# A change to a kernel

A Trainium2 kernel in raw Bass. Each change is traced through the code before it is run; then its result is given, and at the end why.

## The inputs

From the reference program:

~~~python
kernel_name = 'mk_recurrent_d2_jaxref_r8_1112e0'
~~~

The reference program's inputs, by name, type and shape:

~~~text
L0_attn_x: float32 [16, 256, 128]
L0_attn_W_qkv: float32 [384, 128]
L0_attn_W_out: float32 [128, 128]
L0_attn_b_out: float32 [128]
L0_ffn_gate_w: float32 [128, 8]
L0_ffn_w1: float32 [8, 128, 64]
L0_ffn_b1: float32 [8, 64]
L0_ffn_w2: float32 [8, 64, 128]
L0_ffn_b2: float32 [8, 128]
L1_attn_theta_K: float32 [128, 128]
L1_attn_theta_V: float32 [128, 128]
L1_attn_theta_Q: float32 [128, 128]
L1_attn_W0: float32 [128, 128]
L1_attn_b0: float32 [128]
L1_ffn_Wg: float32 [128, 8]
L1_ffn_W1: float32 [8, 128, 512]
L1_ffn_b1: float32 [8, 512]
L1_ffn_W2: float32 [8, 512, 128]
L1_ffn_b2: float32 [8, 128]
~~~

## The kernel

This version passes the check below. Parts that the changes do not touch are left out, as marked.

~~~python
from contextlib import ExitStack
import concourse.bass as bass
from concourse import mybir
F32 = mybir.dt.float32
BF16 = mybir.dt.bfloat16
I32 = mybir.dt.int32
U32 = mybir.dt.uint32
ALU = mybir.AluOpType
ACT = mybir.ActivationFunctionType
AX = mybir.AxisListType
P = 128
LN_EPS = 1e-5
ATT_EPS = 1e-6
NORM_EPS = 1e-9
LR = 0.01
RSQRT_SEED = 0x5F3759DF
EXP_FLOOR = -87.0
HUGE = float(1 << 60)
TILES = 4
LEVELS = 7
BASE = 16
FIRST = BASE.bit_length() - 1
BLOCKS = P // BASE
DIAG = BASE * (BASE + 1)
TILE_ROOM = BLOCKS * BASE * (P + 1)
NEWTON = 3
HALVES = 2
UNIT = HALVES * P
RING = 4
ROW = P + 2
COL_ID, COL_W = P, P + 1
CHOICES = 2
ENDS = ((0, 1), (1, 3), (3, 5), (5, 7), (7, 8))
ENDS_PE = (3, 4)
STORES = (0, 1, 2, 5, 6, 3, 4, 7)
YBUFS = 4
SLOT = P // TILES
PARTS = 3
XBUFS = 5
HALF = P // 2
GATES_LAG = 2
FIRST_IDLE = 12
IDLE = 2
WIDE = (0, 1, 6, 7)
FIRST_X = 2
ROOTS_TO = {0: 1, 1: 3, 3: 8}
ORDER = (
# ... lines 48 to 96 left out
def two_block_kernel(nc, x, W_qkv, W_out, b_out, gate_w, w1_0, b1_0, w2_0, b2_0,
                     theta_K, theta_V, theta_Q, W0, b0, Wg, W1, b1, W2, b2, out):
    seqs, seq_len, D = x.shape
    E = gate_w.shape[1]
    HID0 = E * w1_0.shape[2]
    F = W1.shape[2]
    assert D == P and seq_len == 2 * P
    n_tiles = seqs * seq_len // P
    groups = n_tiles // TILES
    J0 = HID0 // P
    JF = F // P
    HT = E * JF
    tokens = n_tiles * P
    REGION = tokens + UNIT
    MIN_UNITS = 3
    FIRST_UNITS = 1
    FIRST_ALL = FIRST_UNITS * E
    FILLINGS = 2 + RING
    GROUP_SENDS = 16 * CHOICES * TILES
    GW = TILES * P
    RATE = 2.0 * LR / D
    x_rows = x.rearrange("s (h p) d -> p (s h) d", p=P)
    out_rows = out.rearrange("s (h p) d -> p (s h) d", p=P)
    routed = nc.dram_tensor("routed", (E * REGION, ROW), F32, kind="Internal").ap()
    results = nc.dram_tensor("results", (CHOICES * tokens + (FILLINGS + YBUFS) * UNIT, D), F32, kind="Internal").ap()
    n_room = nc.dram_tensor("n_room", (TILES, TILE_ROOM), F32, kind="Internal").ap()
    inv_room = nc.dram_tensor("inv_room", (2, TILES, TILE_ROOM), F32, kind="Internal").ap()
    def whole_rows(room):
        return room[..., 0:P * P]
    def diagonal_blocks(room):
        return (room.rearrange("t (b x) -> (t b) x", b=BLOCKS)[:, 0:BASE * P]
                .rearrange("n (r c) -> n r c", c=P)[:, :, 0:BASE])
    ctx = ExitStack()
    with ctx:
        def sb(name, shape, dt=F32):
            return ctx.enter_context(nc.sbuf_tensor(name, shape, dt))
        def banks(name):
            return ctx.enter_context(nc.psum_tensor(name, [P, 2, 512], F32))
        def sem(name):
            return ctx.enter_context(nc.semaphore(name))
        x_all = sb("x_all", [P, n_tiles, D])
        w1_all = sb("w1_all", [P, E, F])
# ... lines 139 to 160 left out
        ident = sb("ident", [P, P])
# ... lines 162 to 165 left out
        before = sb("before", [P, P], BF16)
        ones_b = sb("ones_b", [P, P], BF16)
        region0 = sb("region0", [P, E])
# ... lines 169 to 190 left out
        GT = 2 * TILES
# ... lines 192 to 212 left out
        filled = sb("filled", [P, E])
        send = [sb(f"send{i}", [P, CHOICES, TILES, ROW]) for i in range(2)]
        cnt_f = sb("cnt_f", [1, E])
        cnt_i = sb("cnt_i", [1, E], I32)
        units_i = sb("units_i", [1, E], I32)
        bound_f = sb("bound_f", [1, E + 1])
        table = sb("table", [1, 2 * E + 2], I32)
        kT = sb("kT", [P, GW])
        qT = sb("qT", [P, GW])
        nT = [sb(f"nT_{i}", [P, TILES, P]) for i in range(2)]
        qkT = [sb(f"qkT_{i}", [P, TILES, P]) for i in range(2)]
        crossT = [sb(f"crossT_{i}", [P, TILES, P]) for i in range(2)]
        inv = [sb(f"inv_{i}", [P, 2, TILES, P]) for i in range(2)]
        xinvT, xinv = ([m[:, k, :, :] for m in inv] for k in range(2))
# ... lines 227 to 240 left out
        y_to = sb("y_to", [P, YBUFS, HALVES], U32)
        spare = sb("spare", [P, YBUFS, HALVES], I32)
        silu_first = sb("silu_first", [P, 1])
        y_wt = sb("y_wt", [P, HALVES])
        def mix1(first, end):
            return w1_all[:, first:end, :].rearrange("p g (t d) -> p (g t) d", d=D)
        res_lower = [w1_all[:, g, :].rearrange("p (a d) -> p a d", d=D) for g in range(groups - 1)] + [nT[0][:, :, :]]
        res_higher = [w2_all[:, g * TILES:(g + 1) * TILES, :] for g in range(groups)]
        psA, psB, psC, psD = (banks(n) for n in ("psA", "psB", "psC", "psD"))
        def rank_bank(g):
            return (psC[:, 1, GW - (TILES + 1) * E:GW] if g == groups - 1 else psA[:, 1, P:P + (TILES + 1) * E])
        def sum_ps_of(g):
            return (psD, psA, psB, psC)[g // 2][:, g % 2, :]
        def tiles(ps, n=TILES):
            return ps.rearrange("p (t d) -> p t d", d=P)[:, 0:n, :]
        def pairs(ps):
            return ps[:, :, :].rearrange("p b (t d) -> p b t d", t=2)
        def by_pair(m):
            return m.rearrange("p (b t) d -> p b t d", b=2)
# ... lines 260 to 274 left out
        dve_order = sem("dve_order")
        apart = sem("apart")
        table_ready = sem("table_ready")
        fill_in = sem("fill_in")
        prefilled = sem("prefilled")
        inv_zeroed = sem("inv_zeroed")
        n_out = sem("n_out")
        n_base_in = sem("n_base_in")
        inv_out = sem("inv_out")
        inv_in = sem("inv_in")
        all_landed = sem("all_landed")
        lower_in = [sem(f"lower_in{g}") for g in range(groups)]
        res_in = [sem(f"res_in{g}") for g in range(groups)]
        S = {n: sem(n) for n in (
            "roots0_ready", "roots1_ready", "xn0_ready", "xt0_ps", "xt0_ready", "v0_ps", "v0_ready", "lg0_read", "k0_ps", "k0_ready", "q0_ps",
            "q0_ready", "d_ready", "th_ready", "tanh_ready", "sel0_ready", "selb_ready", "tok_ready", "weights_ready",
            "kv0_ps", "kv0_ready", "selT_ps", "selT_ready", "att_ps", "z0_ready", "s0_raw", "s0_ready",
            "hid0_ps", "hg0_ready", "y0_ps", "gg0_ready", "silu0_ready", "x1_ready", "xn1_ready",
# ... lines 293 to 307 left out
            "hid_ps",
            "gelu_ready",
            "h1_free",
            "yb_ready",
            "yw_ready",
            *(f"y_sent{i}" for i in range(YBUFS)),
            "out_ps",
            "y_landed",
            "sum_ps", "mix_ready", "silu1_ready", "x2_ready", "x3_ps", "x3_ready", "x_out",
        )}
        SEEDED = {"y_landed": YBUFS, "unit_in": 1, "ring_free": RING, "h1_free": JF,
                  "gelu_ready": JF, "yw_ready": HALVES}
        def wait_on(eng, name, value):
            eng.wait_ge(S[name], value + SEEDED.get(name, 0))
        def blocks(m, lv, odd):
            return m.rearrange("p t (n a b) -> p t n a b", a=2, b=1 << lv)[:, :, :, odd, :]
        def halves(ps, lv, odd, g):
            if g in WIDE:
                return blocks(tiles(ps), lv, odd)
            return packed(ps, lv)
        def packed(ps, lv):
            return ps[:, 0:TILES * HALF].rearrange("p (t n b) -> p t n b", t=TILES, b=1 << lv)
        assert J0 == 4 and BASE == 16 and LEVELS == 7 and E == 8
        def gate_tiles(p):
            first = 0 if p < groups else TILES
            return slice(first, GT if p >= GATES_LAG else TILES)
        def first_pass(eng, work, unit_work):
            for entry in ORDER:
                g, step = entry.split(" ", 1)
                if g == "U":
                    what, *k = step.split()
                    unit_work(what, *map(int, k))
                else:
                    work(step, int(g))
        def resid_banks(g):
            return psD if g < FIRST_X else psC if g == groups - 1 else psB
        MAX_UNITS = (CHOICES * tokens) // UNIT + MIN_UNITS * E
        def unit_bounds(eng, first=0, last=E + 1):
            eng.wait_ge(table_ready, 1)
            return [eng.value_load(table[0:1, e:e + 1], min_val=FIRST_ALL, max_val=MAX_UNITS)
                    for e in range(first, last)]
        def other_units(eng, bounds, hid, out, between=lambda: None):
            for e in range(E):
                hid(bounds[e], e)
                out(bounds[e] - 1, e - 1 if e else E - 1, e)
                with eng.Fori(bounds[e] + 1, bounds[e + 1]) as u:
                    hid(u, e)
                    out(u - 1, e, e)
            between()
            out(bounds[E] - 1, E - 1, None)
        block = ctx.enter_context(nc.Block())
        @block.sync
        def _(sp):
            sp.dma_start(x_all[:, 0:TILES, :], x_rows[:, 0:TILES, :]).then_inc(x_in[0], 16)
            for n, w in ((NAT_Q, W_qkv[0:D, :]), (NAT_K, W_qkv[D:2 * D, :]),
                         (NAT_V, W_qkv[2 * D:3 * D, :]), (NAT_OUT, W_out),
# ... lines 364 to 389 left out
            def load_unit(u, row):
                wait_on(sp, "unit_in", u * 16)
                sp.sem_inc(apart, 1)
                wait_on(sp, "ring_free", u - RING + 1)
                sp.dma_start(ring[:, bass.ds(u % RING, 1), :, :].rearrange("p r a d -> p (r a) d"),
                             routed[bass.ds(row, UNIT), :].rearrange("(a p) d -> p a d", p=P)
                             ).then_inc(S["unit_in"], 16)
            def work(step, g):
# ... lines 398 to 405 left out
                elif step == "diag":
# ... lines 407 to 417 left out
                    elif g == 3:
                        sp.dma_start(b2_all[:, :, :].rearrange("p e d -> p (e d)"),
                                     b2.rearrange("(a e) d -> a (e d)", a=1).broadcast_to([P, E * D])).then_inc(w_l1, 16)
                elif step == "base":
                    if g == 0:
# ... lines 423 to 438 left out
            def unit_work(what, k=0):
                if what == "fill":
                    sp.wait_ge(table_ready, 1)
                    for e in range(E):
                        free = sp.value_load(table[0:1, E + 1 + e:E + 2 + e], min_val=e * REGION,
                                             max_val=e * REGION + tokens)
                        sp.dma_start(routed[bass.ds(free, UNIT), :].rearrange("(a p) d -> p a d", p=P),
                                     fill[:, e % 2, :, :]).then_inc(fill_in, 16)
                elif what == "load":
                    if k == 0:
                        wait_on(sp, "rows_landed", groups - 1)
                        sp.sem_inc(apart, 1)
                    load_unit(k, k % E * REGION + k // E * UNIT)
# ... lines 452 to 456 left out
            for e in range(E):
                with sp.Fori(bounds[e], bounds[e + 1]) as u:
                    load_unit(u, nc.s_assert_within((u - bounds[e] + FIRST_UNITS) * UNIT + e * REGION,
                                                    e * REGION, e * REGION + tokens))
            wait_on(sp, "unit_in", bounds[E] * 16)
            sp.sem_inc(apart, 1)
            sp.sem_inc(S["unit_in"], 2 * 16)
            def load_results(c, to, signal):
                for g in range(groups):
                    at = c * tokens + g * GW
                    sp.dma_start(to[g], results[at:at + GW, :].rearrange("(p t) d -> p t d", t=TILES)
                                 ).then_inc(signal[g], 16)
            wait_on(sp, "y_landed", bounds[E - 1])
            load_results(0, res_lower, lower_in)
            sp.wait_ge(all_landed, 1)
            load_results(1, res_higher, res_in)
            by_dve = 0
            for g in STORES:
                if g in ENDS_PE:
                    sp.wait_ge(S["x3_ready"], ENDS_PE.index(g) + 1)
                else:
                    by_dve += 1
                    sp.wait_ge(S["x2_ready"], by_dve)
                sp.dma_start(out_rows[:, g * TILES:(g + 1) * TILES, :],
                             x_all[:, g * TILES:(g + 1) * TILES, :]).then_inc(S["x_out"], 16)
            sp.wait_ge(S["x_out"], 16 * groups)
        @block.gpsimd
        def _(pool):
            done = [0]
            def ordered(ins):
                ins.then_inc(pool_order, 1)
                done[0] += 1
                pool.wait_ge(pool_order, done[0])
# ... lines 490 to 556 left out
            pool.sem_inc(S["y_landed"], SEEDED["y_landed"])
            def work(step, g):
                par = g % 2
                def ready(*names):
                    for n in names:
                        wait_on(pool, n, g + 1)
                    pool.sem_inc(apart, 1)
# ... lines 564 to 570 left out
                elif step.startswith("send"):
# ... lines 572 to 578 left out
                    for c in range(CHOICES):
                        pool.indirect_dma_start(
                            routed[:, :], bass.IndirectOffsetOnAxis(ap=slot[par][:, c, t:t + 1], axis=0),
                            send[par][:, c, t, :], None).then_inc(S["rows_sent"], 16)
            def send_results(u, buf):
                for a in range(HALVES):
                    wait_on(pool, "yw_ready", u * HALVES + a + 1)
                    pool.sem_inc(apart, 1)
                    pool.indirect_dma_start(
                        results[:, :], bass.IndirectOffsetOnAxis(ap=y_to[:, buf, a:a + 1], axis=0),
                        yw[:, buf, a, :], None).then_inc(S[f"y_sent{buf}"], 16)
                if not (isinstance(u, int) and u == 0):
                    pool.wait_ge(S[f"y_sent{(buf - 1) % YBUFS}"], (u - buf + (YBUFS if buf else 0)) * (16 * HALVES // YBUFS))
                    pool.sem_inc(S["y_landed"], 1)
            def unit_work(what, k=0):
                if what == "sent":
                    pool.wait_ge(S["rows_sent"], groups * GROUP_SENDS)
                    pool.sem_inc(S["rows_landed"], 1)
                elif what == "out":
                    send_results(k, k % YBUFS)
# ... lines 599 to 602 left out
                                         max_val=MAX_UNITS + YBUFS - 1)
            assert FIRST_ALL % YBUFS == 0
            with pool.Fori(FIRST_ALL, rounds_end, YBUFS) as u:
                for buf in range(YBUFS):
                    send_results(u + buf if buf else u, buf)
            pool.wait_ge(S[f"y_sent{YBUFS - 1}"], rounds_end * (16 * HALVES // YBUFS))
            pool.sem_inc(all_landed, 1)
        def load_small(act):
            act.dma_start(b1_nat[0:HT, :], b1.rearrange("e (j p) -> (e j) p", p=P)).then_inc(w_nat, 16)
            act.dma_start(b1_nat[HT:HT + J0, :], b1_0.rearrange("e h -> (e h)")
                          .rearrange("(j p) -> j p", p=P)).then_inc(w_nat, 16)
            act.dma_start(wv_gate0[:, D:], gate_w).then_inc(w_gates, 16)
            act.dma_start(res_gate1[:, D:], Wg).then_inc(w_gates, 16)
        @block.tensor
        def _(pe):
            mm = nc.tensor.matmul
            tr = nc.tensor.transpose
            def idle_products(n, to=psC[:, 1, 0:P]):
                for _ in range(n):
                    mm(to, ident[:, :], ident[:, :], start=True, stop=True)
# ... lines 623 to 631 left out
            tr(psD[:, 1, 3 * P:3 * P + HT + J0], b1_nat[:, :],
               ident[0:HT + J0, 0:HT + J0]).then_inc(prep_ps, 1)
            pe.sem_inc(S["h1_free"], SEEDED["h1_free"])
            def col(t):
                return slice(t * P, (t + 1) * P)
            def work(step, g):
                def ready(name, per=1, k=1):
                    wait_on(pe, name, g * per + k)
# ... lines 640 to 643 left out
                elif step == "wv":
                    pe.wait_ge(prep_sb, 1)
                    mm(psB[:, 0, 0:P], nat[:, NAT_V, :], woutT, start=True, stop=True).then_inc(prep_ps, 1)
                elif step == "weights":
                    pe.wait_ge(prep_sb, 3)
                    mm(psC[:, 0, 0:P], nat[:, NAT_TQ, :], w0T, start=True, stop=True)
                    mm(psB[:, 1, 0:P], nat[:, NAT_TK, :], w0T, start=True, stop=True).then_inc(prep_ps, 1)
                elif step == "xt0":
                    ready("xn0_ready")
# ... lines 653 to 880 left out
            def turn(u):
                pe.wait_ge(S["xu_ready"], u + 1)
                for a in range(HALVES):
                    last = tr(psB[:, 0, col(a)], xu[:, a, :], ident[:, :])
                last.then_inc(S["xuT_ps"], 1)
            def hid(u, e):
                pe.wait_ge(S["xuT_ready"], u + 1)
                for j in range(JF):
                    if j % 2 == 0:
                        wait_on(pe, "gelu_ready", (u - 1) * JF + j + 2)
                    last = mm(psA[:, j // 2, (j % 2) * UNIT:(j % 2 + 1) * UNIT],
                              w1_all[:, e, j * P:(j + 1) * P], xuT[:, :], start=True, stop=True)
                    if j % 2:
                        last.then_inc(S["hid_ps"], 1)
                turn(u + 1)
            def out(u, f, e):
                wait_on(pe, "yw_ready", u * HALVES)
                if e is None:
                    for a in range(HALVES):
                        for k in range(JF):
                            if a == 0:
                                wait_on(pe, "gelu_ready", u * JF + k + 1)
                            last = mm(psC[:, a, 0:D], h1T[:, k, a * P:(a + 1) * P],
                                      w2_all[:, f * JF + k, :], start=(k == 0), stop=(k == JF - 1))
                            if a == HALVES - 1:
                                last.then_inc(S["h1_free"], 1)
                        if a == 0:
                            last.then_inc(S["out_ps"], 1)
                    return
                for k in range(JF):
                    wait_on(pe, "gelu_ready", u * JF + k + 1)
                    for a in range(HALVES):
                        last = mm(psC[:, a, 0:D], h1T[:, k, a * P:(a + 1) * P],
                                  w2_all[:, f * JF + k, :], start=(k == 0), stop=(k == JF - 1))
                        if a == 0 and k == JF - 1:
                            last.then_inc(S["out_ps"], 1)
                    last.then_inc(S["h1_free"], 1)
            def first_out(u):
                wait_on(pe, "yw_ready", u * HALVES)
                for a in range(HALVES):
                    for k in range(JF):
                        if a == 0:
                            wait_on(pe, "gelu_ready", u * JF + k + 1)
                        last = mm(psB[:, 1, col(a)], h1T[:, k, a * P:(a + 1) * P],
                                  w2_all[:, u % E * JF + k, :], start=(k == 0), stop=(k == JF - 1))
                        if a == HALVES - 1:
                            last.then_inc(S["h1_free"], 1)
                    if a == 0:
                        last.then_inc(S["out_ps"], 1)
            def unit_work(what, k=0):
                if what == "first":
                    pe.wait_ge(w_l1, 16 * 3)
                    wait_on(pe, "s0_raw", groups)
                    wait_on(pe, "gg0_ready", groups)
                    wait_on(pe, "res_ready", groups - 1)
                    wait_on(pe, "lg1_read", groups - 1)
                    wait_on(pe, "rank_read", groups - 1)
                    turn(0)
                elif what == "hid":
                    load_bounds(BOUNDS_BY[k])
                    hid(k, k % E)
                elif what == "out":
                    first_out(k)
            bounds = []
            BOUNDS_BY = [min(max(2 * (k - 3), 0) + (k == FIRST_ALL - 1), E + 1) for k in range(FIRST_ALL)]
            def load_bounds(upto):
                if len(bounds) < upto:
                    bounds.extend(unit_bounds(pe, len(bounds), upto))
            first_pass(pe, work, unit_work)
            def lower(g):
                pe.wait_ge(lower_in[g], 16)
                if g == 0:
                    wait_on(pe, "s1_ready", groups)
                elif g == 4:
                    pe.wait_ge(S["xuT_ready"], bounds[E] + 1)
                elif g == 6:
                    wait_on(pe, "yw_ready", bounds[E] * HALVES)
                mm(sum_ps_of(g), ident[:, :], res_lower[g], start=True, stop=False)
            other_units(pe, bounds, hid, out, lambda: lower(0))
            for g in range(1, groups):
                lower(g)
            for g in range(groups):
                pe.wait_ge(res_in[g], 16)
                mm(sum_ps_of(g), ident[:, :], res_higher[g], start=False, stop=True).then_inc(S["sum_ps"], 1)
            for n, g in enumerate(ENDS_PE):
                pe.wait_ge(S["silu1_ready"], n + 1)
                mm(sum_ps_of(n), ident[:, :], x_all[:, g * TILES:(g + 1) * TILES, :], start=True, stop=False)
            for n, g in enumerate(ENDS_PE):
                pe.wait_ge(S["mix_ready"], g + 1)
                mm(sum_ps_of(n), ident[:, :], w1_all[:, g, :], start=False, stop=True).then_inc(S["x3_ps"], 1)
        @block.scalar
        def _(act):
            load_small(act)
            f = nc.scalar.activation
            act.sem_inc(S["gelu_ready"], SEEDED["gelu_ready"])
            def normalise(to, g, rstd, shift, first, signal):
                for t in range(TILES):
                    last = f(to[:, t, 0:D], x_all[:, g * TILES + t, :], ACT.Identity,
                             scale=rstd[:, first + t:first + t + 1], bias=shift[:, first + t:first + t + 1])
                last.then_inc(S[signal], 1)
            def work(step, g):
                par = g % 2
                def ready(name, per=1, k=1):
                    wait_on(act, name, g * per + k)
                if step == "wout":
                    act.wait_ge(prep_ps, 1)
                    f(wT[:, 0:4, :], tiles(psD[:, 0, :]), ACT.Copy).then_inc(prep_sb, 1)
                elif step == "wv":
                    act.wait_ge(prep_ps, 3)
                    f(wv_gate0[:, 0:D], psB[:, 0, 0:P], ACT.Copy).then_inc(prep_sb, 1)
                elif step == "weights":
                    f(wT[:, 4:7, :], tiles(psD[:, 1, :], 3), ACT.Copy)
                    f(b1T[:, :], psD[:, 1, 3 * P:3 * P + HT + J0], ACT.Copy).then_inc(prep_sb, 1)
                    act.wait_ge(prep_ps, 4)
                    f(m_out[:, :], psC[:, 0, 0:P], ACT.Copy).then_inc(prep_sb, 1)
                elif step == "cb0":
                    act.wait_ge(w_small, 16 * 2)
                    f(cb0[:, :], bias_rows[:, 1, :], ACT.Copy, scale=RATE).then_inc(prep_sb, 1)
                elif step == "ln0":
                    wait_on(act, "roots0_ready", 1 + sum(n <= g for n in ROOTS_TO if n))
                    if g:
                        wait_on(act, "xt0_ps", g)
                    normalise(xn, g, rstd0, shift0, g * TILES, "xn0_ready")
                elif step == "norm1":
                    ready("roots1_ready")
                    if g >= 2:
                        wait_on(act, "rows_landed", g - 1)
                    normalise(send[par][:, 0], g, rstd1, shift1, 0, "xn1_ready")
                elif step == "xt0":
                    ready("xt0_ps")
                    f(xnT0[par][:, :], psA[:, 0, :], ACT.Copy).then_inc(S["xt0_ready"], 1)
                elif step == "v":
                    ready("v0_ps")
                    f(by_pair(v0[:, :, :])[:, :, :, 0:D], pairs(psA)[:, :, :, 0:D],
                      ACT.Copy).then_inc(S["v0_ready"], 1)
                elif step == "kv":
                    ready("kv0_ps")
# ... lines 1018 to 1071 left out
                elif step == f"join{LEVELS - 1}":
                    lv = LEVELS - 1
                    ready(f"join{lv}_ps")
                    f(xinvT[par][0:HALF, :, HALF:P],
                      psD[0:HALF, 1, 0:TILES * HALF].rearrange("p (t d) -> p t d", t=TILES),
                      ACT.Copy).then_inc(S[f"xinvT{lv}_ready"], 1)
                elif step.startswith("half"):
                    lv = int(step[4:])
                    ready(f"p{lv}_ps")
                    f(blocks(pn, lv, 0), halves(psD[:, 0, :], lv, 0, g),
                      ACT.Copy).then_inc(S[f"p{lv}_ready"], 1)
                elif step == "turn":
                    ready("xt_ps")
                    f(xinv[par][0:HALF, :, 0:HALF],
                      psD[0:HALF, 0, 0:TILES * HALF].rearrange("p (t d) -> p t d", t=TILES),
                      ACT.Copy).then_inc(S[f"xinv{LEVELS - 2}_ready"], 1)
                elif step == "u1":
                    ready("u1_ps")
                    f(upd[:, 0::2, :], tiles(psD[:, 0, :], 2), ACT.Copy).then_inc(S["u1_ready"], 1)
                elif step == "u2":
                    ready("u2_ps")
                    f(upd[:, 1::2, :], tiles(psD[:, 0, :], 2), ACT.Copy).then_inc(S["u2_ready"], 1)
            def turned(u):
                act.wait_ge(S["xuT_ps"], u + 1)
                f(xuT[:, :], psB[:, 0, 0:UNIT], ACT.Copy).then_inc(S["xuT_ready"], 1)
            def gelus(u, e):
                for j in range(JF):
                    n = e * JF + j
                    if j % 2 == 0:
                        act.wait_ge(S["hid_ps"], u * (JF // 2) + j // 2 + 1)
                    wait_on(act, "h1_free", (u - 1) * JF + j + 1)
                    f(h1T[:, j, :], psA[:, j // 2, (j % 2) * UNIT:(j % 2 + 1) * UNIT], ACT.Gelu,
                      bias=b1T[:, n:n + 1]).then_inc(S["gelu_ready"], 1)
            def out(u, f, e):
                if e is not None:
                    gelus(u + 1, e)
            def unit_work(what, k=0):
                if what == "first":
                    turned(0)
                elif what == "hid":
                    turned(k + 1)
                elif what == "gelu":
                    gelus(0, 0)
                elif what == "out":
                    gelus(k + 1, (k + 1) % E)
                    if k > FIRST_ALL // 2 - 1:
                        bounds.extend(unit_bounds(act, len(bounds), len(bounds) + (E + 1) // 3))
            bounds = []
            first_pass(act, work, unit_work)
            other_units(act, bounds, lambda u, e: turned(u + 1), out)
            f(silu_first[:, :], b1T[:, 0:1], ACT.Silu)
            for g in range(groups):
                act.wait_ge(S["sum_ps"], g + 1)
                f(w1_all[:, g, :], sum_ps_of(g), ACT.Silu).then_inc(S["silu1_ready"], 1)
            for n, g in enumerate(ENDS_PE):
                act.wait_ge(S["x3_ps"], n + 1)
                f(x_all[:, g * TILES:(g + 1) * TILES, :], tiles(sum_ps_of(n)), ACT.Copy).then_inc(S["x3_ready"], 1)
        @block.vector
        def _(dve):
            v = nc.vector
            counted = [0]
            def link(ins):
                ins.then_inc(dve_order, 1)
                counted[0] += 1
                dve.wait_ge(dve_order, counted[0])
            def wait_apart(value, *signals):
                for s in signals:
                    dve.wait_ge(S[s], value)
                dve.sem_inc(apart, 1)
            def weight_products():
                dve.wait_ge(prep_ps, 4)
                dve.wait_ge(prep_sb, 3)
                dve.sem_inc(apart, 1)
                v.tensor_tensor(res_gate1[:, 0:D], tvT, psB[:, 1, 0:P], ALU.subtract).then_inc(prep_dve, 1)
                dve.wait_ge(prep_dve, 1)
                v.tensor_scalar(res_gate1[:, 0:D], res_gate1[:, 0:D], RATE, None, ALU.mult).then_inc(prep_dve, 1)
                dve.sem_inc(S["ring_free"], SEEDED["ring_free"])
                dve.sem_inc(S["yw_ready"], SEEDED["yw_ready"])
                v.tensor_copy(filled[:, :], region0[:, :]).then_inc(prep_dve, 1)
                dve.wait_ge(prep_dve, 3)
            def split_b2():
# ... lines 1153 to 1170 left out
            def moments(stats, mv, first, n, x_first):
                for t in range(n):
                    last = v.bn_stats(stats[:, first + t, :], x_all[:, x_first + t:x_first + t + 1, :])
                link(last)
                for t in range(n):
                    last = v.bn_aggr(mv[:, first + t, :], stats[:, first + t, :])
                link(last)
            def inverse_roots(rstd, shift, mv, first, n, signal):
                ts = slice(first, first + n)
                r, a, ve, sd = rstd[:, ts], nt_a[:, 0:n], var_e[:, 0:n], seed[:, 0:n]
                link(v.tensor_scalar(ve, mv[:, ts, 1], LN_EPS, None, ALU.add))
                link(v.tensor_scalar(sd, ve.bitcast(I32), 1, None, ALU.logical_shift_right))
                link(v.tensor_scalar(r.bitcast(I32), sd, -1.0, float(RSQRT_SEED), ALU.mult, ALU.add))
                for _ in range(NEWTON):
                    link(v.scalar_tensor_tensor(a, r, -0.5, r, ALU.mult, ALU.mult))
                    link(v.tensor_tensor(a, a, ve, ALU.mult))
                    link(v.scalar_tensor_tensor(r, a, 1.5, r, ALU.add, ALU.mult))
                v.scalar_tensor_tensor(shift[:, ts], mv[:, ts, 0], -1.0, r, ALU.mult,
                                       ALU.mult).then_inc(S[signal], 1)
            def shifted(lg, ts, signal):
                m = max_lg[:, ts]
                link(v.tensor_reduce(m, lg, AX.X, ALU.max))
                v.tensor_tensor(by_pair(d_lg[:, ts, :]), lg,
                                by_pair(m.unsqueeze(2)).broadcast_to([P, 2, 2, E]),
                                ALU.subtract).then_inc(S[signal], 1)
            def within(m, size, row, col, rows, cols):
                at = row * BASE + col
                return (m.rearrange("n (i x) -> n i x", x=size * (BASE + 1))[:, :, at:at + rows * BASE]
                        .rearrange("n i (r c) -> n i r c", c=BASE)[:, :, :, 0:cols])
# ... lines 1200 to 1226 left out
            def work(step, g):
                par = g % 2
                group = slice(g * TILES, (g + 1) * TILES)
                def ready(name, per=1, k=1):
                    wait_on(dve, name, g * per + k)
                def four(m):
                    return m.unsqueeze(1).broadcast_to([P, TILES, P])
                def odd_mask(lv):
                    return blocks(four(mask_lv[:, lv - FIRST, :].bitcast(I32)), lv, 1)
                def gates_of(m):
                    return m[:, gate_tiles(g)]
                def each(m, n=E):
                    return m.unsqueeze(2).broadcast_to([P, m.shape[1], n])
                def twice(m):
                    return m.unsqueeze(1).broadcast_to([P, CHOICES, *m.shape[1:]])
# ... lines 1242 to 1350 left out
                elif step == "resid":
# ... lines 1352 to 1354 left out
                    v.tensor_tensor(by_pair(res[g % XBUFS][:, :, :]), pairs(resid_banks(g))[:, :, :, 0:D],
                                    by_pair(four(cb0[:, :])), ALU.subtract).then_inc(S["res_ready"], 1)
                elif step == "slots":
                    if g + GATES_LAG < groups:
# ... lines 1359 to 1365 left out
                    v.tensor_tensor(filled[:, :], filled[:, :], rank_ps[:, TILES * E:],
                                    ALU.add).then_inc(S["rank_read"], 1)
                    ready("rank_read")
                    link(v.tensor_tensor(pick[:, :, c], choice[:, :, c], twice(place[:, :, :]), ALU.mult))
                    link(v.tensor_reduce(slot_f[:, :, :], pick[:, :, c], AX.X, ALU.add))
                    v.tensor_copy(slot[par][:, :, :], slot_f[:, :, :]).then_inc(S["slots_ready"], 1)
                    if g == groups - 2:
                        link(v.scalar_tensor_tensor(filled[:, :], region0[:, :], float(FIRST_UNITS * UNIT),
                                                    filled[:, :], ALU.add, ALU.max))
                    if g == groups - 1:
                        make_table()
                elif step == "gram_n":
                    if g == 0:
# ... lines 1379 to 1411 left out
            def make_table():
# ... lines 1413 to 1421 left out
                                         cnt_f[:, e:e + 1], ALU.add))
                link(v.tensor_scalar(units_i[:, 0:1], bound_f[:, E:E + 1], float(YBUFS - 1), None, ALU.add))
                v.tensor_scalar(table[:, 2 * E + 1:2 * E + 2], units_i[:, 0:1], YBUFS.bit_length() - 1,
                                YBUFS.bit_length() - 1, ALU.logical_shift_right, ALU.logical_shift_left)
                v.tensor_copy(table[:, E + 1:2 * E + 1], filled[0:1, :])
                v.tensor_copy(table[:, 0:E + 1], bound_f[:, :]).then_inc(table_ready, 1)
            def take(u):
                wait_on(dve, "unit_in", u * 16 + 16)
                v.tensor_scalar(xu[:, :, :],
                                ring[:, bass.ds(u % RING, 1), :, 0:D].rearrange("p r a d -> p (r a) d"),
                                1.0, None, ALU.mult).then_inc(S["xu_ready"], 1)
            def take_ahead(u):
                dve.wait_ge(S["xuT_ps"], u + 2)
                take(u + 2)
            def results_of(u, f, ps, one_bank=False):
                wait_on(dve, "yw_ready", u * HALVES)
                wait_on(dve, "y_landed", u - YBUFS + 1)
                at = ring[:, bass.ds(u % RING, 1), :, :]
                mine = bass.ds(u % YBUFS, 1)
                v.tensor_scalar(y_to[:, mine, :].rearrange("p r a -> p (r a)").unsqueeze(2),
                                at[:, :, :, COL_ID:COL_ID + 1].bitcast(I32)
                                .rearrange("p r a d -> p (r a) d"), 0.0, None, ALU.add)
                v.tensor_scalar(y_wt[:, :].unsqueeze(2), at[:, :, :, COL_W:COL_W + 1]
                                .rearrange("p r a d -> p (r a) d"), 1.0, None,
                                ALU.mult).then_inc(S["ring_free"], 1)
                wait_on(dve, "ring_free", u + 1)
                for a in range(HALVES):
                    last = v.tensor_scalar(yb[:, a, :], b2_all[:, f, :], y_wt[:, a:a + 1], None, ALU.mult)
                last.then_inc(S["yb_ready"], 1)
                wait_on(dve, "yb_ready", u + 1)
                for a in range(HALVES):
                    if a == 0 and not one_bank:
                        wait_on(dve, "out_ps", u + 1)
                    else:
                        wait_on(dve, "h1_free", (u + 1) * JF)
                    v.scalar_tensor_tensor(yw[:, mine, a, :], ps[:, a:a + 1, :], y_wt[:, a:a + 1], yb[:, a:a + 1, :],
                                           ALU.mult, ALU.add).then_inc(S["yw_ready"], 1)
            def unit_work(what, k=0):
                if what == "first":
                    take(0)
                    dve.wait_ge(S["xuT_ps"], 1)
                    take(1)
                elif what == "hid":
                    take_ahead(k)
                elif what == "out":
                    results_of(k, k % E, tiles(psB[:, 1, :], HALVES), True)
                    if k > FIRST_ALL // 2 - 1:
                        bounds.extend(unit_bounds(dve, len(bounds), len(bounds) + (E + 1) // 3))
            bounds = []
            first_pass(dve, work, unit_work)
            other_units(dve, bounds, lambda u, e: take_ahead(u), lambda u, f, e: results_of(u, f, psC[:, :, 0:D]))
            wait_on(dve, "yw_ready", bounds[E] * HALVES)
            for n in range(YBUFS - 1):
                wait_on(dve, "y_landed", bounds[E] + n - YBUFS + 1)
                mine = bass.ds((bounds[E] + n) % YBUFS, 1)
                v.tensor_scalar(y_to[:, mine, :].rearrange("p r a -> p (r a)").unsqueeze(2),
                                spare[:, mine, :].rearrange("p r a -> p (r a)").unsqueeze(2), 0.0, None,
                                ALU.add).then_inc(S["yw_ready"], HALVES)
            def finish(first, end):
                ts = slice(first * TILES, end * TILES)
                m = mix1(first, end)
                dve.wait_ge(S["silu1_ready"], end)
                v.tensor_tensor(m, s1[:, ts, :], m, ALU.mult).then_inc(S["mix_ready"], end - first)
                if first not in ENDS_PE:
                    dve.wait_ge(S["mix_ready"], end)
                    v.tensor_tensor(x_all[:, ts, :], x_all[:, ts, :], m, ALU.add).then_inc(S["x2_ready"], end - first)
            dve.wait_ge(S["s1_ready"], groups)
            for first, end in ENDS:
                finish(first, end)
_INS = ['L0_attn_x', 'L0_attn_W_qkv', 'L0_attn_W_out', 'L0_attn_b_out', 'L0_ffn_gate_w', 'L0_ffn_w1',
        'L0_ffn_b1', 'L0_ffn_w2', 'L0_ffn_b2', 'L1_attn_theta_K', 'L1_attn_theta_V',
        'L1_attn_theta_Q', 'L1_attn_W0', 'L1_attn_b0', 'L1_ffn_Wg', 'L1_ffn_W1', 'L1_ffn_b1',
        'L1_ffn_W2', 'L1_ffn_b2']
_OUTS = [((16, 256, 128), 'float32')]
def kernel(**inputs):
    import numpy as _np
# ... lines 1498 to 1502 left out
    for name in _INS:
        a = _np.ascontiguousarray(inputs[name])
        arrays[f"in_{name}_dram"] = a
        args.append(nc.dram_tensor(f"in_{name}_dram", a.shape, _mybir.dt.from_np(a.dtype), kind="ExternalInput").ap())
    for i, (shape, dtype) in enumerate(_OUTS):
        dt = _mybir.dt.from_np(_np.dtype(dtype))
        args.append(nc.dram_tensor(f"out_{i}_dram", shape, dt, kind="ExternalOutput").ap())
# ... lines 1510 to 1514 left out
~~~

## The check

Each version is built for the chip and then run in the instruction-level simulator with its race detector on. The run must end, and the outputs must be finite and agree with the reference within bounds. A version can fail by a data race, a semaphore race, a deadlock, NaN or inf, wrong values, a read of memory that it has not written, or a refusal by the build. The simulator fills memory that was never written with NaN and refuses most reads of bytes that still belong to an earlier tile.

## Change 1, to the kernel above

~~~diff
--- before.py
+++ after.py
@@ -30,9 +30,7 @@
 ROW = P + 2
 COL_ID, COL_W = P, P + 1
 CHOICES = 2
-ENDS = ((0, 1), (1, 3), (3, 5), (5, 7), (7, 8))
-ENDS_PE = (3, 4)
-STORES = (0, 1, 2, 5, 6, 3, 4, 7)
+ENDS = ((0, 1), (1, 2), (2, 4), (4, 6), (6, 7), (7, 8))
 YBUFS = 4
 SLOT = P // TILES
 PARTS = 3
@@ -217,6 +215,10 @@
         units_i = sb("units_i", [1, E], I32)
         bound_f = sb("bound_f", [1, E + 1])
         table = sb("table", [1, 2 * E + 2], I32)
+        held = sb("held", [1, groups - 1, 2])
+        held_i = sb("held_i", [1, groups - 1, 2], I32)
+        reach_f = sb("reach_f", [1, groups - 1, 2])
+        reach = sb("reach", [1, (groups - 1) * 2], I32)
         kT = sb("kT", [P, GW])
         qT = sb("qT", [P, GW])
         nT = [sb(f"nT_{i}", [P, TILES, P]) for i in range(2)]
@@ -250,7 +252,7 @@
         def rank_bank(g):
             return (psC[:, 1, GW - (TILES + 1) * E:GW] if g == groups - 1 else psA[:, 1, P:P + (TILES + 1) * E])
         def sum_ps_of(g):
-            return (psD, psA, psB, psC)[g // 2][:, g % 2, :]
+            return (psD, psA, psB, psC)[(g - 1) // 2][:, (g - 1) % 2, :]
         def tiles(ps, n=TILES):
             return ps.rearrange("p (t d) -> p t d", d=P)[:, 0:n, :]
         def pairs(ps):
@@ -282,7 +284,9 @@
         n_base_in = sem("n_base_in")
         inv_out = sem("inv_out")
         inv_in = sem("inv_in")
-        all_landed = sem("all_landed")
+        half_ps = sem("half_ps")
+        reach_ready = sem("reach_ready")
+        sum_sb = sem("sum_sb")
         lower_in = [sem(f"lower_in{g}") for g in range(groups)]
         res_in = [sem(f"res_in{g}") for g in range(groups)]
         S = {n: sem(n) for n in (
@@ -311,9 +315,8 @@
             "yb_ready",
             "yw_ready",
             *(f"y_sent{i}" for i in range(YBUFS)),
-            "out_ps",
             "y_landed",
-            "sum_ps", "mix_ready", "silu1_ready", "x2_ready", "x3_ps", "x3_ready", "x_out",
+            "sum_ps", "mix_ready", "silu1_ready", "x2_ready", "x_out",
         )}
         SEEDED = {"y_landed": YBUFS, "unit_in": 1, "ring_free": RING, "h1_free": JF,
                   "gelu_ready": JF, "yw_ready": HALVES}
@@ -461,22 +464,33 @@
             wait_on(sp, "unit_in", bounds[E] * 16)
             sp.sem_inc(apart, 1)
             sp.sem_inc(S["unit_in"], 2 * 16)
-            def load_results(c, to, signal):
-                for g in range(groups):
-                    at = c * tokens + g * GW
-                    sp.dma_start(to[g], results[at:at + GW, :].rearrange("(p t) d -> p t d", t=TILES)
-                                 ).then_inc(signal[g], 16)
+            def load_results(c, g, to, signal):
+                at = c * tokens + g * GW
+                sp.dma_start(to[g], results[at:at + GW, :].rearrange("(p t) d -> p t d", t=TILES)
+                             ).then_inc(signal[g], 16)
+            def units_for(g, c):
+                return sp.value_load(reach[0:1, 2 * g + c:2 * g + c + 1], min_val=FIRST_ALL, max_val=MAX_UNITS)
+            sp.wait_ge(reach_ready, 1)
+            for g in range(groups - 2):
+                wait_on(sp, "y_landed", units_for(g, 0))
+                sp.sem_inc(apart, 1)
+                load_results(0, g, res_lower, lower_in)
+            wait_on(sp, "y_landed", units_for(0, 1))
+            sp.sem_inc(apart, 1)
+            load_results(1, 0, res_higher, res_in)
             wait_on(sp, "y_landed", bounds[E - 1])
-            load_results(0, res_lower, lower_in)
-            sp.wait_ge(all_landed, 1)
-            load_results(1, res_higher, res_in)
-            by_dve = 0
-            for g in STORES:
-                if g in ENDS_PE:
-                    sp.wait_ge(S["x3_ready"], ENDS_PE.index(g) + 1)
-                else:
-                    by_dve += 1
-                    sp.wait_ge(S["x2_ready"], by_dve)
+            sp.sem_inc(apart, 1)
+            for g in range(groups - 2, groups):
+                load_results(0, g, res_lower, lower_in)
+            for g in range(1, groups - 1):
+                wait_on(sp, "y_landed", units_for(g, 1))
+                sp.sem_inc(apart, 1)
+                load_results(1, g, res_higher, res_in)
+            wait_on(sp, "y_landed", bounds[E])
+            sp.sem_inc(apart, 1)
+            load_results(1, groups - 1, res_higher, res_in)
+            for g in range(groups):
+                sp.wait_ge(S["x2_ready"], g + 1)
                 sp.dma_start(out_rows[:, g * TILES:(g + 1) * TILES, :],
                              x_all[:, g * TILES:(g + 1) * TILES, :]).then_inc(S["x_out"], 16)
             sp.wait_ge(S["x_out"], 16 * groups)
@@ -606,7 +620,7 @@
                 for buf in range(YBUFS):
                     send_results(u + buf if buf else u, buf)
             pool.wait_ge(S[f"y_sent{YBUFS - 1}"], rounds_end * (16 * HALVES // YBUFS))
-            pool.sem_inc(all_landed, 1)
+            pool.sem_inc(S["y_landed"], 1)
         def load_small(act):
             act.dma_start(b1_nat[0:HT, :], b1.rearrange("e (j p) -> (e j) p", p=P)).then_inc(w_nat, 16)
             act.dma_start(b1_nat[HT:HT + J0, :], b1_0.rearrange("e h -> (e h)")
@@ -905,15 +919,13 @@
                             if a == HALVES - 1:
                                 last.then_inc(S["h1_free"], 1)
                         if a == 0:
-                            last.then_inc(S["out_ps"], 1)
+                            last.then_inc(half_ps, 1)
                     return
                 for k in range(JF):
                     wait_on(pe, "gelu_ready", u * JF + k + 1)
                     for a in range(HALVES):
                         last = mm(psC[:, a, 0:D], h1T[:, k, a * P:(a + 1) * P],
                                   w2_all[:, f * JF + k, :], start=(k == 0), stop=(k == JF - 1))
-                        if a == 0 and k == JF - 1:
-                            last.then_inc(S["out_ps"], 1)
                     last.then_inc(S["h1_free"], 1)
             def first_out(u):
                 wait_on(pe, "yw_ready", u * HALVES)
@@ -925,8 +937,6 @@
                                   w2_all[:, u % E * JF + k, :], start=(k == 0), stop=(k == JF - 1))
                         if a == HALVES - 1:
                             last.then_inc(S["h1_free"], 1)
-                    if a == 0:
-                        last.then_inc(S["out_ps"], 1)
             def unit_work(what, k=0):
                 if what == "first":
                     pe.wait_ge(w_l1, 16 * 3)
@@ -949,25 +959,19 @@
             first_pass(pe, work, unit_work)
             def lower(g):
                 pe.wait_ge(lower_in[g], 16)
-                if g == 0:
+                if g == 1:
                     wait_on(pe, "s1_ready", groups)
-                elif g == 4:
+                elif g == 5:
                     pe.wait_ge(S["xuT_ready"], bounds[E] + 1)
-                elif g == 6:
+                elif g == 7:
                     wait_on(pe, "yw_ready", bounds[E] * HALVES)
                 mm(sum_ps_of(g), ident[:, :], res_lower[g], start=True, stop=False)
-            other_units(pe, bounds, hid, out, lambda: lower(0))
+            other_units(pe, bounds, hid, out, lambda: lower(1))
+            for g in range(2, groups):
+                lower(g)
             for g in range(1, groups):
-                lower(g)
-            for g in range(groups):
                 pe.wait_ge(res_in[g], 16)
                 mm(sum_ps_of(g), ident[:, :], res_higher[g], start=False, stop=True).then_inc(S["sum_ps"], 1)
-            for n, g in enumerate(ENDS_PE):
-                pe.wait_ge(S["silu1_ready"], n + 1)
-                mm(sum_ps_of(n), ident[:, :], x_all[:, g * TILES:(g + 1) * TILES, :], start=True, stop=False)
-            for n, g in enumerate(ENDS_PE):
-                pe.wait_ge(S["mix_ready"], g + 1)
-                mm(sum_ps_of(n), ident[:, :], w1_all[:, g, :], start=False, stop=True).then_inc(S["x3_ps"], 1)
         @block.scalar
         def _(act):
             load_small(act)
@@ -1120,12 +1124,11 @@
             first_pass(act, work, unit_work)
             other_units(act, bounds, lambda u, e: turned(u + 1), out)
             f(silu_first[:, :], b1T[:, 0:1], ACT.Silu)
-            for g in range(groups):
-                act.wait_ge(S["sum_ps"], g + 1)
+            act.wait_ge(sum_sb, 1)
+            f(mix1(0, 1), mix1(0, 1), ACT.Silu).then_inc(S["silu1_ready"], 1)
+            for g in range(1, groups):
+                act.wait_ge(S["sum_ps"], g)
                 f(w1_all[:, g, :], sum_ps_of(g), ACT.Silu).then_inc(S["silu1_ready"], 1)
-            for n, g in enumerate(ENDS_PE):
-                act.wait_ge(S["x3_ps"], n + 1)
-                f(x_all[:, g * TILES:(g + 1) * TILES, :], tiles(sum_ps_of(n)), ACT.Copy).then_inc(S["x3_ready"], 1)
         @block.vector
         def _(dve):
             v = nc.vector
@@ -1369,6 +1372,8 @@
                     link(v.tensor_tensor(pick[:, :, c], choice[:, :, c], twice(place[:, :, :]), ALU.mult))
                     link(v.tensor_reduce(slot_f[:, :, :], pick[:, :, c], AX.X, ALU.add))
                     v.tensor_copy(slot[par][:, :, :], slot_f[:, :, :]).then_inc(S["slots_ready"], 1)
+                    if g < groups - 1:
+                        link(v.tensor_copy(held[:, g, :], filled[0:1, E - 2:E]))
                     if g == groups - 2:
                         link(v.scalar_tensor_tensor(filled[:, :], region0[:, :], float(FIRST_UNITS * UNIT),
                                                     filled[:, :], ALU.add, ALU.max))
@@ -1425,6 +1430,16 @@
                                 YBUFS.bit_length() - 1, ALU.logical_shift_right, ALU.logical_shift_left)
                 v.tensor_copy(table[:, E + 1:2 * E + 1], filled[0:1, :])
                 v.tensor_copy(table[:, 0:E + 1], bound_f[:, :]).then_inc(table_ready, 1)
+                def per_group(m):
+                    return m.unsqueeze(1).broadcast_to([1, groups - 1, 2])
+                link(v.tensor_tensor(reach_f[:, :, :], held[:, :, :], per_group(region0[0:1, E - 2:E]), ALU.subtract))
+                link(v.tensor_scalar(held_i[:, :, :], reach_f[:, :, :], float(UNIT - 1), None, ALU.add))
+                link(v.tensor_scalar(held_i[:, :, :], held_i[:, :, :], UNIT.bit_length() - 1, None,
+                                     ALU.logical_shift_right))
+                link(v.tensor_scalar(reach_f[:, :, :], held_i[:, :, :], float(FIRST_UNITS), -float(FIRST_UNITS),
+                                     ALU.max, ALU.add))
+                v.tensor_tensor(reach[:, :].rearrange("a (p e) -> a p e", e=2), reach_f[:, :, :],
+                                per_group(bound_f[:, E - 2:E]), ALU.add).then_inc(reach_ready, 1)
             def take(u):
                 wait_on(dve, "unit_in", u * 16 + 16)
                 v.tensor_scalar(xu[:, :, :],
@@ -1433,7 +1448,7 @@
             def take_ahead(u):
                 dve.wait_ge(S["xuT_ps"], u + 2)
                 take(u + 2)
-            def results_of(u, f, ps, one_bank=False):
+            def results_of(u, f, ps, by_halves=False):
                 wait_on(dve, "yw_ready", u * HALVES)
                 wait_on(dve, "y_landed", u - YBUFS + 1)
                 at = ring[:, bass.ds(u % RING, 1), :, :]
@@ -1450,8 +1465,8 @@
                 last.then_inc(S["yb_ready"], 1)
                 wait_on(dve, "yb_ready", u + 1)
                 for a in range(HALVES):
-                    if a == 0 and not one_bank:
-                        wait_on(dve, "out_ps", u + 1)
+                    if a == 0 and by_halves:
+                        dve.wait_ge(half_ps, 1)
                     else:
                         wait_on(dve, "h1_free", (u + 1) * JF)
                     v.scalar_tensor_tensor(yw[:, mine, a, :], ps[:, a:a + 1, :], y_wt[:, a:a + 1], yb[:, a:a + 1, :],
@@ -1464,30 +1479,36 @@
                 elif what == "hid":
                     take_ahead(k)
                 elif what == "out":
-                    results_of(k, k % E, tiles(psB[:, 1, :], HALVES), True)
+                    results_of(k, k % E, tiles(psB[:, 1, :], HALVES))
                     if k > FIRST_ALL // 2 - 1:
                         bounds.extend(unit_bounds(dve, len(bounds), len(bounds) + (E + 1) // 3))
             bounds = []
             first_pass(dve, work, unit_work)
-            other_units(dve, bounds, lambda u, e: take_ahead(u), lambda u, f, e: results_of(u, f, psC[:, :, 0:D]))
-            wait_on(dve, "yw_ready", bounds[E] * HALVES)
-            for n in range(YBUFS - 1):
-                wait_on(dve, "y_landed", bounds[E] + n - YBUFS + 1)
-                mine = bass.ds((bounds[E] + n) % YBUFS, 1)
-                v.tensor_scalar(y_to[:, mine, :].rearrange("p r a -> p (r a)").unsqueeze(2),
-                                spare[:, mine, :].rearrange("p r a -> p (r a)").unsqueeze(2), 0.0, None,
-                                ALU.add).then_inc(S["yw_ready"], HALVES)
+            other_units(dve, bounds, lambda u, e: take_ahead(u),
+                        lambda u, f, e: results_of(u, f, psC[:, :, 0:D], e is None))
+            def spare_places():
+                wait_on(dve, "yw_ready", bounds[E] * HALVES)
+                for n in range(YBUFS - 1):
+                    wait_on(dve, "y_landed", bounds[E] + n - YBUFS + 1)
+                    mine = bass.ds((bounds[E] + n) % YBUFS, 1)
+                    v.tensor_scalar(y_to[:, mine, :].rearrange("p r a -> p (r a)").unsqueeze(2),
+                                    spare[:, mine, :].rearrange("p r a -> p (r a)").unsqueeze(2), 0.0, None,
+                                    ALU.add).then_inc(S["yw_ready"], HALVES)
+            dve.wait_ge(lower_in[0], 16)
+            dve.wait_ge(res_in[0], 16)
+            v.tensor_tensor(mix1(0, 1), mix1(0, 1), res_higher[0], ALU.add).then_inc(sum_sb, 1)
             def finish(first, end):
                 ts = slice(first * TILES, end * TILES)
                 m = mix1(first, end)
                 dve.wait_ge(S["silu1_ready"], end)
                 v.tensor_tensor(m, s1[:, ts, :], m, ALU.mult).then_inc(S["mix_ready"], end - first)
-                if first not in ENDS_PE:
-                    dve.wait_ge(S["mix_ready"], end)
-                    v.tensor_tensor(x_all[:, ts, :], x_all[:, ts, :], m, ALU.add).then_inc(S["x2_ready"], end - first)
+                dve.wait_ge(S["mix_ready"], end)
+                v.tensor_tensor(x_all[:, ts, :], x_all[:, ts, :], m, ALU.add).then_inc(S["x2_ready"], end - first)
             dve.wait_ge(S["s1_ready"], groups)
             for first, end in ENDS:
                 finish(first, end)
+                if first == 0:
+                    spare_places()
 _INS = ['L0_attn_x', 'L0_attn_W_qkv', 'L0_attn_W_out', 'L0_attn_b_out', 'L0_ffn_gate_w', 'L0_ffn_w1',
         'L0_ffn_b1', 'L0_ffn_w2', 'L0_ffn_b2', 'L1_attn_theta_K', 'L1_attn_theta_V',
         'L1_attn_theta_Q', 'L1_attn_W0', 'L1_attn_b0', 'L1_ffn_Wg', 'L1_ffn_W1', 'L1_ffn_b1',
~~~

### Trace

1. Hunks in order.
- `ENDS` regrouped; `ENDS_PE`, `STORES` removed.
- New `held`, `held_i`, `reach_f`, `reach`, 14 values each.
- `sum_ps_of(g)` shifted by one group.
- `all_landed`, `out_ps`, `x3_*` removed; `half_ps`, `reach_ready`, `sum_sb` added.
- SP loads results per group, gated on `y_landed` at values read from `reach`; stores wait on `x2_ready`.
- Pool ends with an increment of `y_landed`.
- PE: `half_ps` in the last `out`; sums for groups 1 to 7 only.
- ACT: Silu in place on `mix1(0, 1)` after `sum_sb`.
- DVE: fills `held` and `reach`; `by_halves`; group 0 summed in SBUF; `spare_places()` moved after `finish(0, 1)`.

2. Numbers: 32 tiles, groups = 8, E = 8, UNIT = 256, FIRST_ALL = 8, YBUFS = 4, HALVES = 2; `res_lower` views `w1_all[:, g, :]` as 4 tiles, so F = 512 and JF = 4. Let B = `bounds[E]`, the total unit count.

3. What `y_landed` counts. `send_results(u)` issues unit u's DMAs, waits for unit u-1's `y_sent`, then adds 1. For u = 5, buf = 1: `y_sent0` >= (5-1+4)*8 = 64, units 0 and 4. Good. So the unseeded count n means units 0..n-1 have landed, and it is given only inside `send_results(n)`, after `wait_on(pool, "yw_ready", n*2 + a + 1)`. Count n given there therefore needs the DVE to have produced unit n, real or spare.

4. The new operands. `held` is written by `tensor_copy(held[:, g, :], filled[0:1, E - 2:E])` for g = 0..6, after `ready("rank_read")`, under `link`. At g = 6 the copy precedes the max on `filled` and is linked. `make_table` runs at g = 7, so all seven rows exist before the subtract. All operands are SBUF on partition 0, so the two-input ops start in one quadrant. The shift is int32 to int32. `bound_f` was written before the linked `units_i` op. `reach` is read by SP only after `sp.wait_ge(reach_ready, 1)`. No unwritten read here.

5. The value of `reach`. With c = rows in expert 6 or 7 from groups 0..g: `reach = bound_f[e] + max(ceil(c/256), 1) - 1`. Unit `bounds[e] + k` holds rows (k+1)*256 onward, so rows below c lie in units up to `bounds[e] + ceil(c/256) - 2`; count `reach` covers them. For c = 600: units `bounds[e]` and `bounds[e]+1`, count `bounds[e]+2`. Matches. The range FIRST_ALL..MAX_UNITS holds. The lower choice is never expert 7, if the names `lower`/`higher` and the old `bounds[E - 1]` wait mean what they say; the gating lines are left out. Units of lower experts come earlier in the count.

6. Can the DVE's new waits precede what they depend on? After `other_units` the DVE waits `lower_in[0]` and `res_in[0]` before `spare_places()`. SP issues those after `units_for(g, 0)` for g = 0..5 and `units_for(0, 1)`. Column 0 is at most `bounds[7]`, given in `send_results(bounds[7])`, a real unit when expert 7 has further units. The first part of `make_table` is left out; MAX_UNITS uses `MIN_UNITS * E` with MIN_UNITS = 3, which points to at least two further units per expert, B >= `bounds[7]` + 2. `units_for(0, 1)`: group 0 has 512 tokens, so c <= 512 and the value is at most `bounds[7] + 1` <= B-1. Unit B-1 is produced by the last `results_of`. With that floor no cycle forms. Without it, a cycle would need expert 7's last unit to be the one group 0 reaches; near-even routing gives about 128 rows from group 0 (value `bounds[7]`) against about 1024 in total.

7. Does PE block before the last `out`? `between()` is now `lower(1)`, needing `lower_in[1]`, issued after `units_for(1, 0)` <= `bounds[7]` <= B-2. PE at that point has done `out(B-2)`, so `results_of(B-2)` and count B-2 are reachable. If the value were B-1 it would deadlock; the floor of step 6 excludes that, as does even routing (B = `bounds[7]` + 3 or more).

8. Do the earlier loads overwrite live weights? `res_lower[g]` is `w1_all[:, g]`, read by `hid` for expert g. Loads g = 0..5 wait for count >= `bounds[6]`; unit `bounds[6]-1` and all before it have landed, which chains through `yw_ready`, `h1_free`, `gelu_ready`, `hid_ps` to every `hid` of experts 0..5 and of the first-pass units. g = 6 waits `bounds[7]`, as before; `nT[0]` likewise. `res_higher[g]` is `w2_all[:, 4g:4g+4]`, expert g's second weights; g = 0..6 wait count >= `bounds[7]`, so `out` for experts 0..6 is complete. g = 7 waits B. All ordered.

9. Does the load of `results` overlap scatters in flight? Yes in time, for other rows of the same tensor. The passing lower load at `bounds[E-1]` also overlaps expert 7's scatters, which points to tracking by actual rows but does not prove it. Rows of choice c, group g are written only by units counted in step 5. Filling rows go beyond `CHOICES * tokens` by the shape of `results`. This holds as long as step 5's assumption on choice order does.

10. Count B. If B % 4 != 0, `send_results(B)` is a spare unit needing `yw_ready` 2B+1, 2B+2 from `spare_places()` n = 0. That runs after `finish(0, 1)`, which needs `silu1_ready` 1 (ACT after `sum_sb`) and `s1_ready`; none depends on B. Spare n = 0 waits count B-3, n = 2 waits B-1: available. If B % 4 == 0, the final `pool.sem_inc(S["y_landed"], 1)` lifts B-1 to B after `y_sent3`; bufs 0..2 were waited in-loop. All increments come from Pool in order, so each value has one meaning. SP's `units_for(g, 1)` may reach B for g = 1 to 6; the same spare, or the final increment when B % 4 == 0, resolves it.

11. Banks. g = 1,2: psD; 3,4: psA; 5,6: psB; 7: psC bank 0. The waits moved with the banks: psD at g = 1 behind `s1_ready`, psB bank 0 at g = 5 behind `xuT_ready`, psC bank 0 at g = 7 behind `yw_ready`. psA at g = 3 follows `out(B-1)`, which waited `gelu_ready` for all four gelus. Each group has its own bank, so `start=True` clears no open group. ACT waits `sum_ps` >= g for the g-th increment.

12. `results_of`. Mid-loop, a = 0 now waits `h1_free` (u+1)*4, a stronger wait; the Trainium skill, "TensorE: Matmul & The Clock Gate", states matmuls end in program order, so both banks are complete. `h1_free` does not depend on this DVE step. For the last unit `half_ps` fires once on a = 0, k = 3, an instruction that carries no other increment; DVE reads bank 0 while PE writes bank 1.

13. Group 0 path. DVE add after both DMA semaphores, `sum_sb`, ACT Silu in place, `silu1_ready` 1, multiply, `mix_ready`, add, `x2_ready`. Shapes are [P, 4, 128] on each side. `x2_ready` rises 1, 2, 4, 6, 7, 8; SP waits 1..8, and multi-step increments existed for the same wait pattern. `finish(1, 2)` overwrites nothing the spares use. ACT's Silu for g >= 1 overwrites `w1_all[:, g]` after `sum_ps`, behind `lower(g)`.

14. Forecast. No fault is certain. The riskiest new accesses are the early `results` loads and overwrites of `w1_all` and `w2_all[:, 0:4]`, closed by `wait_on(sp, "y_landed", units_for(g, c))`. Residual risks, in order: a race on `results` if choice order differs, a deadlock if expert 7 has too few units, a build refusal from added register loads on SP. The version should pass.

Verdict before the run: it passes the check (chance of passing: 70 in 100).

### Result

The version passed the check. It also gave the right result on a Trainium2 chip.

## Why change 1 passed

A near version failed with a data race:

~~~text
RaceCondition: Single-core race (core 0)
WRITE(filled) without proper synchronization with prior op READ(filled) which is DVE instruction #777, but this WRITE is only synchronized with DVE instructions through #775.
Prior Instruction I-7173 : DVE TensorCopy out=[dt.float32@held_set+12:[[14, 1], [1, 2]]] in=[dt.float32@filled_set+6:[[8, 1], [1, 2]]] 
[cut]
~~~

From that version to this one:

~~~diff
--- before.py
+++ after.py
@@ -285,5 +285,4 @@
         inv_out = sem("inv_out")
         inv_in = sem("inv_in")
-        all_landed = sem("all_landed")
         half_ps = sem("half_ps")
         reach_ready = sem("reach_ready")
@@ -488,5 +487,6 @@
                 sp.sem_inc(apart, 1)
                 load_results(1, g, res_higher, res_in)
-            sp.wait_ge(all_landed, 1)
+            wait_on(sp, "y_landed", bounds[E])
+            sp.sem_inc(apart, 1)
             load_results(1, groups - 1, res_higher, res_in)
             for g in range(groups):
@@ -621,5 +621,5 @@
                     send_results(u + buf if buf else u, buf)
             pool.wait_ge(S[f"y_sent{YBUFS - 1}"], rounds_end * (16 * HALVES // YBUFS))
-            pool.sem_inc(all_landed, 1)
+            pool.sem_inc(S["y_landed"], 1)
         def load_small(act):
             act.dma_start(b1_nat[0:HT, :], b1.rearrange("e (j p) -> (e j) p", p=P)).then_inc(w_nat, 16)
@@ -1374,5 +1374,5 @@
                     v.tensor_copy(slot[par][:, :, :], slot_f[:, :, :]).then_inc(S["slots_ready"], 1)
                     if g < groups - 1:
-                        v.tensor_copy(held[:, g, :], filled[0:1, E - 2:E])
+                        link(v.tensor_copy(held[:, g, :], filled[0:1, E - 2:E]))
                     if g == groups - 2:
                         link(v.scalar_tensor_tensor(filled[:, :], region0[:, :], float(FIRST_UNITS * UNIT),
~~~

The tightest spot is the new copy out of `filled` in the "slots" step. At g = 6 both `g < groups - 1` and `g == groups - 2` hold, so `v.tensor_copy(held[:, g, :], filled[0:1, E - 2:E])` reads `filled` and the very next Vector instruction, the `scalar_tensor_tensor` with `ALU.add, ALU.max`, writes it.

The near version issued that copy bare. The message names it: I-7173 reads `filled_set+6` (columns E - 2 = 6 and 7) and writes `held_set+12`, which is row 6 at 2 values a row. The WRITE itself is cut; the code identifies it as the max, which at g = 6 is the next Vector instruction and writes `filled` with no wait in front of it. It was synchronized only through #775, the last `link`, on the `tensor_reduce`; the `slot` copy and the `held` copy (#777) follow it.

The deciding rule comes from the message: a Vector write needs a wait or an explicit drain covering an earlier Vector read of the same bytes; program order does not count. `link(...)` increments `dve_order` on the copy and waits for it, which closes the pair.

The max also stands in the passing kernel, where no bare reader stood directly in front of it: `ready("rank_read")` covers the `ALU.add` on `filled`. The Trainium skill, "VectorE: DVE Perf Modes", measures stale same-engine read-after-write only, so harm from this write-after-read on a chip is not run.

The trace in hindsight. Step 4 decided it: "At g = 6 the copy precedes the max on `filled` and is linked", the pair the near version's race points to. One clause is false as written: step 3 says a count of `y_landed` is given only inside `send_results(n)`, but the last count comes from the `pool.sem_inc(S["y_landed"], 1)` after the loop, as step 10 itself notes. Steps 5 and 9 rested on the choice order in left-out gating lines. Steps 6 and 7 guessed a floor of two further units per expert from `MIN_UNITS`, since the start of `make_table` is left out. Step 9 left open how indirect scatters to `results` are tracked. The result settles, for these inputs, that the early loads raise no race, no deadlock forms and the build accepts the added `value_load` calls; skewed routing is not run. Step 14 ranked the early loads riskiest and left out the `filled` pair.

To carry over. When a raw Bass change adds a Vector read of a running buffer such as `filled`, find the next Vector write of that buffer on every loop trip, including trips where two `if` branches both fire. Check that a semaphore wait such as `link`, or an explicit drain, stands between the read and that write.
